# A change to a kernel

A Trainium2 kernel in raw Bass. Each change is traced through the code before it is run; then its result is given, and at the end why.

## The inputs

From the reference program:

~~~python
kernel_name = 'mk_decoder_postln_d2_seqx_r8_83b1b7'
~~~

The reference program's inputs, by name, type and shape:

~~~text
x: float32 [8, 128, 512]
ctx_4096: float32 [8, 128, 512]
L0_attn_Wq: float32 [512, 512]
L0_attn_bq: float32 [512]
L0_attn_Wk: float32 [512, 512]
L0_attn_bk: float32 [512]
L0_attn_Wv: float32 [512, 512]
L0_attn_bv: float32 [512]
L0_attn_Wo: float32 [512, 512]
L0_attn_bo: float32 [512]
L0_ffn_base_W: float32 [512, 512]
L0_ffn_gate_W: float32 [28, 512]
L0_ffn_lora_A: float32 [28, 8, 512]
L0_ffn_lora_B: float32 [28, 512, 8]
L1_attn_Wqkv: float32 [1536, 512]
L1_attn_q_ln_w: float32 [512]
L1_attn_q_ln_b: float32 [512]
L1_attn_k_ln_w: float32 [512]
L1_attn_k_ln_b: float32 [512]
L1_attn_Wout: float32 [512, 512]
L1_xattn_Wq: float32 [1536, 512]
L1_xattn_Wk: float32 [384, 512]
L1_xattn_Wv: float32 [384, 512]
L1_xattn_Wo: float32 [512, 1536]
L1_ffn_A: float32 [8, 16, 512]
L1_ffn_B: float32 [8, 512, 16]
L1_ffn_Wr: float32 [8, 512]
L1_ffn_br: float32 [8]
~~~

## The kernel

This version passes the check below. Parts that the changes do not touch are left out, as marked.

~~~python
from contextlib import ExitStack
import numpy as np
import concourse.bass as bass
from concourse import mybir
F32 = mybir.dt.float32
F32R = mybir.dt.float32r
BF16 = mybir.dt.bfloat16
ALU = mybir.AluOpType
ACT = mybir.ActivationFunctionType
AX = mybir.AxisListType.X
P = 128
B, L, D = 8, 128, 512
KT = D // P
SLOTS = 2
TRIPS = B // SLOTS
LAYERS = 6
H, HD = 32, 16
HT = P // HD
PAD = 2 * HD
GROUPS = P // PAD
STEPS = 4
# ... lines 22 to 27 stand in the diff
XT = 2 * L
TOPK = int(2 * np.log(L))
NE, ER = 28, 8
GH = NE // 2
# ... lines 32 to 35 left out
ARENA, ARENA_END = 16512, 229344
# ... lines 37 to 86 left out
def nth(trip, per_trip, j, before=0):
    return trip * per_trip + (j + before)
def decoder(nc, a, out):
    A0, AC, MOE, A1, XA, FF = range(LAYERS)
# ... lines 91 to 93 left out
    with es:
        place = [ARENA]
# ... lines 96 to 100 left out
        def sem(name):
            return es.enter_context(nc.semaphore(name))
        def per_slot(name):
            return [sem(f"{name}{s}") for s in range(SLOTS)]
        both = range(SLOTS)
# ... lines 106 to 111 left out
        def region(at, k, n, parts=P):
# ... lines 113 to 115 left out
        LOW, HIGH = 0, 16384
# ... lines 117 to 119 left out
        SPARE = HIGH + 6144
# ... lines 121 to 140 left out
        def early(name, shape, at):
            return nc.alloc_sbuf_tensor_at(name, shape, F32, offset=ARENA + 4 * at)
        table = early("table", [P, 12 * P], SPARE + 32 * P)
        (DX, DC, DCS, DO, DOS, DL, I1, I2, E1, E2, O1, O2) = [table[:, i * P:(i + 1) * P] for i in range(12)]
# ... lines 145 to 151 left out
        x_all = sb("x_all", [P, B, D])
        cin = [sb(f"cin{s}", [P, D]) for s in both]
        tank = [sb(f"tank{s}", [P, TANK]) for s in both]
        st = [sb(f"stats{s}", [P, 176]) for s in both]
        lag2 = [early(f"lag2_{s}", [P, KT, 8], SPARE + 44 * P + 32 * s) for s in both]
        gate2 = [early(f"gate2_{s}", [P, 8], SPARE + 44 * P + 64 + 8 * s) for s in both]
# ... lines 158 to 163 stand in the diff
        bank = [[es.enter_context(nc.psum_tensor(f"bank{s}_{i}", [P, 512], F32)) for i in range(4)] for s in both]
# ... lines 165 to 171 stand in the diff
            return tank[s][0:parts, at:at + n]
        vv = [view(0, H * PAD * i, H * PAD) for i in range(2)]
        turnedR, oT, o_sum = view(0, 2048, 1024), view(0, 3072, 512), view(0, 3584, 512)
        nm, nmT = [view(1, 256 + 128 * i, P) for i in range(2)], [view(1, 512 + 128 * i, P, H) for i in range(2)]
        tok = [view(1, 768 + 512 * i, 512) for i in range(2)]
        by_column = [view(1, 1792 + 512 * i, D) for i in range(4)]
        bq_row, bk_row, bv_row, bo_row = by_column
        causal = view(1, 3840, 2 * PAD)
# ... lines 180 to 182 left out
            return vv[s].rearrange("p (h x) -> p h x", x=2 * PAD)[:, :, e * PAD + (1 - e) * HD:e * PAD + (1 - e) * HD + HD]
        def every_other(ap, e):
# ... lines 185 to 197 stand in the diff
        xp = [view(s, 1792, XG * XT) for s in both]
        xpT = [view(s, 2816, XG * XT) for s in both]
        xqT = [region(at, 1, XG * P, XD) for at in (AT_AL, AT_BL)]
        xks = [(xk_split[:, s, 0, :], xk_split[:, s, 1, :]) for s in both]
        places = ([(j * WIDE // P, j * WIDE % P, j, 0, WIDE) for j in range(4)]
                  + [(4 * WIDE // P, j * NARROW, j, WIDE, NARROW) for j in range(4)])
        xq = [cin[s][:, 0:XG * XD] for s in both]
# ... lines 205 to 211 left out
        w_split = sem("w_split")
# ... lines 213 to 239 left out
        max_rows = sem("max_rows")
# ... lines 241 to 243 left out
        pv_psum = per_slot("pv_psum")
        pv_turned = per_slot("pv_turned")
        o_turned = sem("o_turned")
        branch_added = sem("branch_added")
        tables_ready = sem("tables_ready")
        ld_rows = sem("ld_rows")
        o_hi = sem("o_hi")
        o_ready = sem("o_ready")
# ... lines 252 to 259 stand in the diff
        cross_ready = sem("cross_ready")
        corr_psum = sem("corr_psum")
# ... lines 262 to 269 left out
        shift_ready = sem("shift_ready")
        mixture_psum = sem("mixture_psum")
# ... lines 272 to 304 left out
        FREE = len(raw)
        PIECES_A0 = 2 * TRIPS
# ... lines 307 to 348 left out
        def batch(l, b, per=1, j=1):
            return (l * B + b) * per + j
# ... lines 351 to 358 left out
        def x_place(l, b):
            if l == 1 and b < SLOTS:
                return region(SPARE + (RING + b) * 16 * P, KT, P)
            s, x = X_AT[b % RING]
            return hTh[:, :, s, x, :], hTl[:, :, s, x, :]
        START = FIRST + 5
        def during_MOE(trip):
# ... lines 366 to 371 stand in the diff
            return i // STEPS, i % STEPS % 2, i % STEPS // 2
        def mix(trip, y):
# ... lines 374 to 390 left out
        def all_tiles(name, at, k, n, parts=P):
# ... lines 392 to 418 left out
        def _(sp):
            def row(src, b):
                return src[bass.ds(b, 1)].rearrange("b p d -> (b p) d")
            def load_x(b):
                sp.dma_start(x_all[:, b, :], row(a["x"], b)).then_inc(x_loaded[b] if b < SLOTS else x_rest, 16)
            def fetch(pieces, trip, per_trip, before, which):
                for p, (src, n, parts, _, _) in list(enumerate(pieces))[which]:
                    sp.wait_ge(w_split, nth(trip, per_trip, FREE + p - 1, before))
                    sp.dma_start(raw[p % 2][0:parts, 0:n], src).then_inc(raw_loaded[p % 2], 16)
            def load_context(src, b, s):
                sp.dma_start(cin[s][:, :], row(src, b)).then_inc(c_loaded[s], 16)
            def context_used(trip, s):
                sp.wait_ge(xqT_psum[s], nth(trip, XKV, XKV))
            def store(trip, s):
                sp.wait_ge(x_ready[s], seq(trip, FF))
                sp.dma_start(row(out, trip * SLOTS + s), xb(trip, s)).then_inc(stored[s], 16)
            load_x(0)
            sp.dma_start(ident[:, :], a["masks"][:, 0:P]).then_inc(ld_masks, 16)
            sp.dma_start(raw_w0(0), a["w0_q"]).then_inc(ld_w0[0], 16)
            for i, n in enumerate(("bq", "bk")):
                sp.dma_start(by_column[i], a[n].partition_broadcast(P)).then_inc(ld_c, 16)
            sp.dma_start(small[:, :], a["small"]).then_inc(ld_c, 16)
            sp.dma_start(raw_w0(1), a["w0_k"]).then_inc(ld_w0[1], 16)
            sp.dma_start(causal, a["masks"][:, P:]).then_inc(ld_c, 16)
            load_x(1)
            sp.dma_start(raw_w0(2), a["w0_v"]).then_inc(ld_w0[2], 16)
            sp.dma_start(bv_row, a["bv"].partition_broadcast(P)).then_inc(ld_c, 16)
            sp.dma_start(bo_row, a["bo"].partition_broadcast(P)).then_inc(ld_c, 16)
            sp.dma_start(br_row[:, :], a["br"].partition_broadcast(P)).then_inc(ld_c, 16)
            sp.dma_start(raw_w0(3), a["w0_o"]).then_inc(ld_w0[3], 16)
            for b in range(SLOTS, B):
                load_x(b)
            def rows_of_maxima(l, b):
                sp.wait_ge(max_rows, batch(l, b))
                for e in range(2):
                    at = HD * (1 - e)
                    sp.dma_start(qk[b % RING][at:P:PAD, e, :, :], nmT[b % 2][e * H // 2:(e + 1) * H // 2, :]).then_inc(max_loaded[b % 2], 16)
            def extra_rows(l, b):
                sp.wait_ge(qk_rows, batch(l, b, 2, 2))
                for e in range(2):
                    for g in range(GROUPS):
                        at = g * PAD + HD * (1 - e) + 1
                        sp.dma_start(qk[b % RING][at:at + 4, e:e + 3:2, :, :], a["extra"][l, e, g]).then_inc(extra_loaded[b % 2], 16)
            def self_attention(l):
                pieces, before = ((pieces_during_A0, 0), (pieces_during_A1, PIECES_A1))[l]
                fetch(pieces(0), 0, 2, before, slice(0, 2))
                for i in range(FIRST, LAST):
# ... lines 466 to 468 left out
                    if l == 0 and i == STEPS * B - 2:
                        sp.wait_ge(exp_ready, step(0, STEPS * (B - 2) - 1, 2))
                        sp.dma_start(table[:, :], a["dft"]).then_inc(ld_c, 16)
# ... lines 472 to 478 left out
                        extra_rows(l, b + 1)
            for s in both:
# ... lines 481 to 496 stand in the diff
                swapped_rows(b)
                sp.wait_ge(ctx_psum, 2 * b + 2)
                if b + 2 < B:
                    load_context(a["ctx"], b + 2, b % 2)
                else:
# ... lines 502 to 508 stand in the diff
            self_attention(1)
            fetch(pieces_from_A1(), 0, 0, PIECES_XV, slice(2, None))
            for t in range(TRIPS - 1):
                for s in both:
# ... lines 513 to 517 left out
            for s in both:
                sp.wait_ge(stored[s], 16 * TRIPS)
        @block.tensor
        def _(pe):
            mm = nc.tensor.matmul
# ... lines 523 to 540 left out
            def bank_taken(u):
# ... lines 542 to 554 left out
                elif kind == "max":
                    pe.wait_ge(max_rows, batch(l, b))
                else:
                    pe.wait_ge(branch_added, batch(l, b))
# ... lines 559 to 591 left out
            def maxima_turned(l, b):
                u = m_uses[l, "max", b]
                pe.wait_ge(max_ready, step(l, STEPS * b + STEPS - 1, 2))
                bank_taken(u)
                nc.tensor.transpose(m_bank[u % 2][:, 0:P], nm[b % 2], ident[:, :]).then_inc(m_full[u % 2], 1)
# ... lines 597 to 604 left out
            def scores(l, i):
# ... lines 606 to 634 left out
                if scored(j):
                    hide_later(t_bank, 1, order).then_inc(shifted_psum, 1)
            def weigh_values(l, b, e):
                pe.wait_ge(exp_ready, step(l, STEPS * b + 2 * e + 1, 2))
                pe.wait_ge(v_ready, batch(l, b))
                pe.wait_ge(pv_turned[e], batch(l, b, 1, 0))
                for m in range(KT):
                    for g in range(GROUPS):
                        h = HT * m + 2 * g + e
                        ins = mm(r_bank[e][g * PAD:(g + 1) * PAD, m * P:(m + 1) * P], vv[b % 2][:, h * PAD:(h + 1) * PAD],
                                 pT[e][:, g, m * P:(m + 1) * P], start=True, stop=True)
                ins.then_inc(pv_psum[e], 1)
            def attention_out(l, b):
                s, u = O_AT[0], m_uses[l, "o", b]
                pe.wait_ge(o_ready, batch(l, b))
# ... lines 650 to 656 stand in the diff
                w = (w_o0, w_o1)[l]
                for k in range(KT):
                    ins = mm3(m_bank[u % 2][:, :], (hTh[:, k, s, 0, :], hTl[:, k, s, 0, :]), pair(w, ALL, k), k == 0, k == KT - 1)
                ins.then_inc(m_full[u % 2], 1)
            def attention_step(l, i):
                b, r = i // STEPS, i % STEPS
                if of_step(i, "max") is not None:
                    maxima_turned(l, b - 1)
                scores(l, i)
                if r == 1 and 0 <= b - 2 < B:
                    weigh_values(l, b - 2, 1)
                if r == 3 and 0 <= b - 1 < B:
                    weigh_values(l, b - 1, 0)
                if of_step(i, "x") is not None:
                    x_rows_turned(l, b + 2)
                if of_step(i, "o") is not None:
                    attention_out(l, b - 3)
                if of_step(i, "qT") is not None:
                    rows_turned(l, 0, b + 1)
                if of_step(i, "v") is not None:
                    projected(l, "v", b)
                if of_step(i, "kT") is not None:
                    rows_turned(l, 1, b + 1)
                for kind in "qk":
                    if of_step(i, kind) is not None:
                        projected(l, kind, b + 2)
            def x_spectrum(b):
                pe.wait_ge(x_ready[b % 2], seq(b // 2, A0))
                if b == 0:
                    pe.wait_ge(max_ready, step(0, STEPS * B - 1, 2))
                    pe.wait_ge(ld_c, 16 * (EARLY + 1))
                else:
                    pe.wait_ge(ctxf_ready, 2 * b)
                mm(bank[0][2][:, :], DX, x_all[:, b, :], start=True, stop=True).then_inc(xf_psum, 1)
            def even_spectrum(b):
                pe.wait_ge(c_loaded[b % 2], 16 * (b // 2 + 1))
                if b > 0:
                    pe.wait_ge(ctxf_ready, 2 * b - 1)
                mm(bank[0][0][:, :], DC, cin[b % 2][:, :], start=True, stop=True).then_inc(ctx_psum, 1)
            def odd_spectrum(b):
                pe.wait_ge(xf_ready, b + 1)
                mm(bank[0][2][:, :], DO, cin[b % 2][:, :], start=True, stop=True).then_inc(ctx_psum, 1)
# ... lines 699 to 713 stand in the diff
                if b == 0:
                    for e in range(2):
                        pe.wait_ge(pv_turned[e], batch(0, B - 1))
                elif b == B - 1:
# ... lines 718 to 723 left out
            def lag_spectrum(b):
                pe.wait_ge(lagwT_ready, b + 1)
                if b == B - 1:
                    pe.wait_ge(mixture_added, B - 1)
                for i, t in enumerate((DX, DL)):
                    mm(lag_bank[b][i][:, :], t, lagv[b % 2], start=True, stop=True).then_inc(lagf_psum, 1)
            def shifted_sum(b):
                if b == 0:
                    pe.wait_ge(branch_added, batch(0, B - 2))
                elif b == 1:
                    pe.wait_ge(branch_added, batch(0, B - 1))
                else:
                    pe.wait_ge(mixture_added, b - 1)
# ... lines 737 to 743 stand in the diff
                    lag_weights_to_lags(k - 1)
                    lag_spectrum(k - 1)
                if k + 1 < B:
                    correlation(k + 1)
                if k + 2 < B:
                    x_spectrum(k + 2)
                    even_spectrum(k + 2)
                    odd_spectrum(k + 2)
                if k == B - 1:
# ... lines 753 to 759 stand in the diff
                for k in range(KT):
                    ins = mm3(bank[s][0][:, 0:NG], xT(s, k), pair(w_gl, ALL, k), k == 0, k == KT - 1)
# ... lines 762 to 796 left out
            def cross_q(trip, s, g):
                if g == 0:
                    pe.wait_ge(xT_ready[s], turned(trip, XA))
                else:
                    pe.wait_ge(xqk_ready[s], nth(trip, XKV, g))
                    pe.wait_ge(w_split, FREE + PIECES_XQ[g - 1] + KT)
# ... lines 803 to 840 left out
            def cross_out(trip, s, g):
                pe.wait_ge(xo_ready[s], nth(trip, XKV, g + 1))
                pe.wait_ge(w_split, FREE + PIECES_XO[g] + XG * XD // P)
# ... lines 844 to 870 left out
            for i in range(FIRST, DRAIN):
                attention_step(0, i)
            maxima_turned(0, B - 1)
# ... lines 874 to 894 stand in the diff
            pe.wait_ge(lagexp_ready, B)
            pe.wait_ge(w_split, FREE + PIECES_MOE)
            for trip in range(TRIPS):
# ... lines 898 to 908 left out
                if trip == 1:
                    pe.wait_ge(w_split, FREE + PIECES_QKV1)
# ... lines 911 to 914 left out
            pe.wait_ge(exp_ready, step(1, B * STEPS - 1, 2))
# ... lines 916 to 918 left out
            pe.wait_ge(w_split, FREE + PIECES_XV)
            for trip in range(TRIPS):
                each(cross_q, trip, 0)
                pe.wait_ge(w_split, FREE + PIECES_XV + KT)
# ... lines 923 to 940 left out
            pe.wait_ge(w_split, FREE + PIECES_FF)
# ... lines 942 to 945 left out
        def _(act):
            av = nc.scalar.activation
            copy = nc.scalar.copy
            def xT_split(trip, s, y, ahead, b):
                act.wait_ge(xT_psum[s], turned(trip, y, ahead))
                copy(hTh[:, :, s, 1, :], tiles(bank[s][b][:, :])).then_inc(xT_hi[s], 1)
# ... lines 952 to 954 left out
            def split_hi(pieces, p, trip, per_trip, done):
                src, hi, _ = halves(pieces, p)
                act.wait_ge(raw_loaded[p % 2], loaded_piece(p, trip, per_trip, done))
                copy(hi, src).then_inc(w_hi, 1)
# ... lines 959 to 962 left out
            def x_rows_split(l, b):
                u = m_uses[l, "x", b]
                act.wait_ge(m_full[u % 2], u // 2 + 1)
                copy(x_place(l, b)[0], tiles(m_bank[u % 2][:, :])).then_inc(x_rows_hi, 1)
            def first_weights(i):
                act.wait_ge(ld_w0[i], 16)
                for e in range(2):
                    copy(half_w0(i, 0, e), raw_half(i, e)).then_inc(w0_hi, 1)
# ... lines 971 to 981 left out
            def maxima_rows(l, b):
# ... lines 983 to 986 left out
                copy(nmT[b % 2], m_bank[u % 2][0:H, 0:P]).then_inc(max_rows, 1)
            def probs(l, j):
                act.wait_ge(shifted_psum, step(l, j))
                b, rows, e = shared(j)
                if l == 0 and j < STEPS:
                    act.wait_ge(w0_ready, 4)
                if b > 0 or l == 1:
                    act.wait_ge(pv_psum[e], batch(l, b, 1, 0))
                for n in range(2):
# ... lines 996 to 1001 stand in the diff
                b, r = i // STEPS, i % STEPS
                if of_step(i, "max") is not None:
                    maxima_rows(l, b - 1)
                if of_step(i - 1, "kT") is not None:
                    qk_split(l, 1, b + 1)
                if scored(i - LAG):
                    probs(l, i - LAG)
                if of_step(i, "x") is not None and (l, b + 2) != (0, 0):
                    x_rows_split(l, b + 2)
                if r == 3 and 0 <= b - 2 < B:
                    o_split(l, b - 2)
                if of_step(i, "qT") is not None:
                    qk_split(l, 0, b + 1)
                if l == 0 and i in (-3, 0):
                    first_weights(2 + (i == 0))
                if r == 1 and 0 <= b < B:
                    split_hi(pieces(b // 2), b % 2, b // 2, 2, before)
            def x_spectrum(b):
                act.wait_ge(xf_psum, b + 1)
                if b >= 2:
                    act.wait_ge(cross_ready, b - 1)
                copy(xf[b % 2][:, :], bank[0][2][:, :]).then_inc(xf_ready, 1)
            def context_spectrum(b, i):
                act.wait_ge(ctx_psum, 2 * b + i + 1)
# ... lines 1026 to 1034 stand in the diff
                    act.wait_ge(x_biased, B)
                elif b == 1:
                    act.wait_ge(o_ready, batch(0, B - 1))
                for m in range(KT):
                    ins = av(lage[b % 2][:, m * P:(m + 1) * P], corr_bank[b][:, m * P:(m + 1) * P], ACT.Exp,
                             bias=st[b % 2][:, LAGNEG.start + m:LAGNEG.start + m + 1], scale=1.0)
                ins.then_inc(lagexp_ready, 1)
            def lag_weights(b):
                act.wait_ge(lagsum_ready, b + 1)
                for m in range(KT):
                    at = slice(m * P, (m + 1) * P)
                    ins = av(lage[b % 2][:, at], lage[b % 2][:, at], ACT.Copy,
                             scale=st[b % 2][:, LAGSUM.start + m:LAGSUM.start + m + 1])
                ins.then_inc(lagw_ready, 1)
            def lag_weightsT(b):
                act.wait_ge(lagwT_psum, b + 1)
                copy(lagv[b % 2], lag_bank[b][1][:, :]).then_inc(lagwT_ready, 1)
            def lag_spectrum(b):
                for i in range(2):
                    act.wait_ge(lagf_psum, 2 * b + i + 1)
                    if b > 0:
                        act.wait_ge(shift_ready, 2 * (b - 1) + i + 1)
                    copy(lagf[i][:, :], lag_bank[b][i][:, :]).then_inc(lagf_ready, 1)
            def norm_mixture(b):
                s = b % 2
                act.wait_ge(mixture_rstd, 2 * b + 2)
                av(x_all[:, b, :], x_all[:, b, :], ACT.Identity, bias=st[s][:, LAGSHIFT], scale=st[s][:, LAGRSTD]).then_inc(mixture_ready, 1)
# ... lines 1062 to 1080 stand in the diff
                   ).then_inc(mixexp_ready[s], 1)
            def gated_split(trip, s):
                act.wait_ge(mixedT_psum[s], mix(trip, MOE))
                copy(hTh[0:GH * ER, 0:2, s, 0, :], tiles(bank[s][2][0:GH * ER, 0:2 * P], 2)).then_inc(inner_hi[s], 1)
            def context_split(trip, s):
# ... lines 1086 to 1088 left out
                copy(hTh[:, :, s, 0, :], tiles(cin[s][:, :])).then_inc(inner_hi[s], 1)
# ... lines 1090 to 1098 left out
            def cross_kept_values(trip, s, n):
                act.wait_ge(xv_psum[s], nth(trip, 2, n + 1))
                t = 1 - n
                copy(xv[s][:, t * NKV:(t + 1) * NKV], bank[s][3][:, 0:NKV]).then_inc(xv_ready[s], 1)
            def cross_q(trip, s, g):
# ... lines 1104 to 1106 left out
                copy(xq[s], bank[s][2][:, 0:XG * XD]).then_inc(xq_ready[s], 1)
            def cross_split(trip, s, g):
# ... lines 1109 to 1112 left out
                copy(xqT[s][0][:, 0, :], bank[s][2][0:XD, :]).then_inc(xqk_hi[s], 1)
# ... lines 1114 to 1122 left out
            def cross_heads(trip, s, g):
                act.wait_ge(xo_psum[s], nth(trip, XKV, g + 1))
                n = XG * XD // P
                copy(hTh[:, 0:n, s, 0, :], tiles(bank[s][0][:, 0:XG * XD], n)).then_inc(xo_hi[s], 1)
# ... lines 1127 to 1130 left out
            def low_split(trip, s):
                act.wait_ge(mixedT_psum[s], mix(trip, FF))
                copy(hTh[:, 0, s, 0, :], bank[s][2][:, 0:P]).then_inc(inner_hi[s], 1)
# ... lines 1134 to 1144 left out
                first_weights(i)
            for i in range(FIRST, DRAIN + 1):
# ... lines 1147 to 1172 stand in the diff
                each(gated_split, trip)
                if trip + 1 < TRIPS:
                    each(xT_split, trip, MOE, 1, 0)
                close_layer(MOE, trip)
                for i in during_MOE(trip):
                    attention_step(1, i)
# ... lines 1179 to 1203 left out
        def _(pool):
            nc.gpsimd.memset(half[:, :], -0.5).then_inc(consts_ready, 1)
            for i in range(FREE):
                nc.gpsimd.memset(raw[i][:, 0:1], 0.0).then_inc(w_split, 1)
# ... lines 1208 to 1235 left out
            def o_rest(l, b):
                pool.wait_ge(o_hi, batch(l, b))
                nc.gpsimd.tensor_tensor(hTl[:, :, O_AT[0], O_AT[1], :], tiles(o_sum), f32(hTh[:, :, O_AT[0], O_AT[1], :]), ALU.subtract
                                        ).then_inc(o_ready, 1)
            def norm_rows(y, b):
                s, trip = b % 2, b // 2
                pool.wait_ge(ln_var[s], seq(trip, y))
                steps_done(nc.gpsimd.tensor_tensor(st[s][:, RSTD], st[s][:, MV][:, 1:2], half[:, 0:1], ALU.pow))
                nc.gpsimd.tensor_scalar(x_all[:, b, :], x_all[:, b, :], st[s][:, MV][:, 0:1], st[s][:, RSTD], ALU.subtract, ALU.mult
                                        ).then_inc(x_ready[s], 1)
            def attention_step(l, i):
# ... lines 1247 to 1281 left out
            def split_lo(pieces, p, trip, per_trip, done):
                src, hi, lo = halves(pieces, p)
                pool.wait_ge(w_hi, nth(trip, per_trip, p + 1, done))
                nc.gpsimd.tensor_tensor(lo, src, f32(hi), ALU.subtract).then_inc(w_split, 1)
            def split(pieces, p, trip, per_trip, before, alone):
# ... lines 1287 to 1291 left out
                nc.gpsimd.tensor_tensor(lo, src, f32(hi), ALU.subtract).then_inc(w_split, 1)
# ... lines 1293 to 1295 left out
            def piece(p):
                if p == 0:
                    pool.wait_ge(v_ready, B)
                if p in (5, 6):
                    pool.wait_ge(exp_ready, step(0, STEPS * B - 1, 2))
                if p == 2 + 3 * KT:
                    pool.wait_ge(branch_added, batch(0, B - 1))
                if p in HALVED:
                    split_lo(pieces_during_AC(), p, 0, 0, PIECES_A0 - HALVED.start)
                else:
                    split(pieces_during_AC(), p, 0, 0, PIECES_A0, -halved(p))
            def constants_of_AC():
                pool.wait_ge(exp_ready, step(0, STEPS * (B - 2) - 1, 2))
                for s in both:
# ... lines 1310 to 1312 left out
            def rows_without_partner(r):
                if r == 0:
# ... lines 1315 to 1351 stand in the diff
                pool.wait_ge(mixture_var, b + 1)
                nc.gpsimd.tensor_tensor(st[s][:, LAGRSTD], st[s][:, LAGMV][:, 1:2], half[:, 0:1], ALU.pow).then_inc(mixture_rstd, 1)
                pool.wait_ge(mixture_rstd, 2 * b + 1)
                nc.gpsimd.tensor_scalar(st[s][:, LAGSHIFT], st[s][:, LAGMV][:, 0:1], st[s][:, LAGRSTD], -1.0, ALU.mult, ALU.mult
# ... lines 1356 to 1366 stand in the diff
                attention_step(0, i)
# ... lines 1368 to 1388 stand in the diff
            for p in range(B + 3, 2 + 3 * KT):
                piece(p)
            for trip in range(TRIPS):
                if trip == 1:
                    rstd_mixture(B - 1)
# ... lines 1394 to 1414 left out
        def _(dve):
# ... lines 1416 to 1429 left out
            def x_rows_rest(l, b):
# ... lines 1431 to 1433 left out
                v.tensor_tensor(lo, tiles(m_bank[u % 2][:, :]), f32(hi), ALU.subtract).then_inc(x_rows, 1)
# ... lines 1435 to 1441 left out
            def values(l, b):
# ... lines 1443 to 1445 left out
                if b >= 2:
                    dve.wait_ge(pv_psum[0], batch(l, b - 2))
                    dve.wait_ge(pv_psum[1], batch(l, b - 2))
# ... lines 1449 to 1455 left out
            def biased(i, b):
# ... lines 1457 to 1460 left out
                v.tensor_tensor(tok[i], m_bank[u % 2][:, :], by_column[i], ALU.add).then_inc(tok_ready, 1)
            def clipped(i, b):
# ... lines 1463 to 1466 left out
                v.tensor_scalar(tok[i], m_bank[u % 2][:, :], -8.0, 8.0, ALU.max, ALU.min).then_inc(tok_raw, 1)
# ... lines 1468 to 1502 left out
            def add_branch(l, b):
# ... lines 1504 to 1507 left out
                v.tensor_tensor(x_all[:, b, :], m_bank[u % 2][:, :], x_all[:, b, :], ALU.add).then_inc(branch_added, 1)
            def row_moments(l, b):
                s = b % 2
                dve.wait_ge(branch_added, batch(l, b))
# ... lines 1512 to 1515 left out
            def attention_step(l, i):
# ... lines 1517 to 1549 left out
            def top_lags(b):
                dve.wait_ge(corr_psum, b + 1)
                if b == 0:
                    dve.wait_ge(x_biased, B)
                elif b == 1:
                    dve.wait_ge(o_turned, batch(0, B - 1))
# ... lines 1556 to 1585 left out
            def add_mixture(b):
                s = b % 2
                dve.wait_ge(mixture_psum, b + 1)
                v.tensor_tensor(x_all[:, b, :], m_bank[b % 2][:, :], x_all[:, b, :], ALU.add).then_inc(mixture_added, 1)
                dve.wait_ge(mixture_added, b + 1)
                if b >= 2:
                    dve.wait_ge(mixture_ready, b - 1)
                steps_done(AC, 0, v.bn_stats(st[s][:, LAGBN], x_all[:, b, :]))
                steps_done(AC, 0, v.bn_aggr(st[s][:, LAGMV], st[s][:, LAGBN]))
                var = st[s][:, LAGMV][:, 1:2]
                v.tensor_scalar(var, var, EPS, None, ALU.add).then_inc(mixture_var, 1)
# ... lines 1597 to 1604 stand in the diff
                steps_done(MOE, trip, v.tensor_copy(logits[:, 0:NE], bank[s][0][:, 0:NE]))
                hold()
                steps_done(MOE, trip, v.max(st[s][:, TOP2], logits))
                v.tensor_scalar(st[s][:, ONE_A], st[s][:, TOP2][:, 0:1], -1.0, None, ALU.mult).then_inc(mixmax_ready[s], 1)
# ... lines 1609 to 1611 left out
            def gated(trip, s):
# ... lines 1613 to 1618 left out
                v.tensor_tensor(hg[s].rearrange("p (e r) -> p e r", e=NE), bank[s][0][:, NE:NG].rearrange("p (e r) -> p e r", e=NE),
                                e.unsqueeze(2).broadcast_to([P, NE, ER]), ALU.mult).then_inc(mixed_ready[s], 1)
# ... lines 1621 to 1659 left out
            def routes(trip, s):
# ... lines 1661 to 1664 left out
                v.tensor_scalar(st[s][:, ONE_A], st[s][:, ONE_C], -1.0, None, ALU.mult).then_inc(mixmax_ready[s], 1)
            def routed(trip, s):
# ... lines 1667 to 1670 left out
                v.tensor_tensor(low[s].rearrange("p (h r) -> p h r", h=LH), bank[s][0][:, 0:LH * LR].rearrange("p (h r) -> p h r", h=LH),
                                e.unsqueeze(2).broadcast_to([P, LH, LR]), ALU.mult).then_inc(mixed_ready[s], 1)
# ... lines 1673 to 1708 left out
            dve.wait_ge(consts_ready, ONES[0] + 6)
            top_lags(0)
# ... lines 1711 to 1724 stand in the diff
                if trip == 0:
                    add_mixture(B - 2)
                each(gated, trip)
                if trip == 1:
                    add_mixture(B - 1)
# ... lines 1730 to 1793 left out
~~~

## The check

Each version is built for the chip and then run in the instruction-level simulator with its race detector on. The run must end, and the outputs must be finite and agree with the reference within bounds. A version can fail by a data race, a semaphore race, a deadlock, NaN or inf, wrong values, a read of memory that it has not written, or a refusal by the build. The simulator fills memory that was never written with NaN and refuses most reads of bytes that still belong to an earlier tile.

## Change 1, to the kernel above

~~~diff
--- before.py
+++ after.py
@@ -22,6 +22,7 @@
 LAG = 5
 FIRST, LAST = -2 * STEPS, STEPS * B + 11
 RING = 3
+SPEC_AT = (0, 1, 2, 3, 0, 1, 2, 0)
 XH, XKV, XD = 16, 4, 96
 XG = XH // XKV
 WIDE, NARROW = 64, 32
@@ -158,6 +159,7 @@
         gates = [early(f"gates{s}", [P, 3, NE + 8], SPARE + 44 * P + 80 + 112 * s) for s in both]
         qk = [early(f"qk{i}", [P, 4, KT, P], SPARE + i * 16 * P) for i in range(RING)]
         pT = [early(f"pT{e}", [P, GROUPS, KT * P], SPARE + (RING + e) * 16 * P) for e in range(2)]
+        at_hT = place[0]
         hTh = sb("hTh", [P, KT, SLOTS, 2, P], F32R)
         hTl = sb("hTl", [P, KT, SLOTS, 2, P], F32R)
         xk_split = sb("xk_split", [XD, SLOTS, 2, XT], F32R)
@@ -165,7 +167,7 @@
         s_bank, t_bank, r_bank = (bank[0][0], bank[0][2]), (bank[0][3], bank[1][0]), (bank[1][2], bank[1][3])
         m_bank = bank[0][1], bank[1][1]
         lag_bank = [r_bank] * (B - 1) + [m_bank]
-        corr_bank = [m_bank[1]] + [t_bank[b % 2] for b in range(1, B)]
+        corr_bank = [m_bank[0]] + [t_bank[b % 2] for b in range(1, B)]
         def xb(trip, s):
             return x_all[:, trip * SLOTS + s, :]
         def view(s, at, n, parts=P):
@@ -185,13 +187,18 @@
             return ap.rearrange("p (h e d) -> p h e d", e=2, d=HD)[:, :, e, :]
         xf = [early(f"xf{i}", [P, D], SPARE + D * i) for i in range(2)]
         lagf = [early(f"lagf{i}", [P, D], SPARE + 8 * P + D * i) for i in range(2)]
-        shifted = [early(f"shifted{i}", [P, D], SPARE + RING * 16 * P + D * i) for i in range(4)]
+        rows_of_hT = [nc.alloc_sbuf_tensor_at(f"rows_of_hT{i}", [P, D], F32, offset=at_hT + 4 * D * i)[:, :] for i in range(8)]
+        sums_of = [early(f"shifted{i}", [P, D], SPARE + RING * 16 * P + D * i)[:, :] for i in range(4)], rows_of_hT[4:]
+        shifted = [sums_of[b % 2 if b + 1 < B else 0] for b in range(B)]
         spec = [[view(1 - r, D * i, D) for i in range(4)] for r in range(2)]
         spec.append([early(f"spec{i}", [P, D], SPARE + (RING + 1) * 16 * P + D * i)[:, :] for i in range(4)])
-        pr = [[view(1 - s, 2048 + 512 * i, 512) for i in range(2)] for s in both]
+        spec.append(rows_of_hT[0:4])
+        spec = [spec[r] for r in SPEC_AT]
+        pr = [[view(1 - b % 2, 2048 + 512 * i, 512) for i in range(2)] for b in range(B)]
+        pr[1] = sums_of[0][0:2]
         lagv = [view(1 - s, 3072, 512) for s in both]
         lage = [view(1 - s, 3584, 512) for s in both]
-        hg = [view(1, 256 * s, NE * ER) for s in both]
+        hg = [view(0, 256 * s, NE * ER) for s in both]
         low = [view(s, 0, P) for s in both]
         xkT = [view(s, 0, XKV * XT, XD) for s in both]
         xv = [view(s, 1024, 2 * NKV) for s in both]
@@ -252,8 +259,8 @@
         pool_step = sem("pool_step")
         ctx_psum = sem("ctx_psum")
         ctxf_ready = sem("ctxf_ready")
-        even_swapped = [sem(f"even_swapped{r}") for r in range(RING)]
-        odd_swapped = [sem(f"odd_swapped{r}") for r in range(RING)]
+        even_swapped = [sem(f"even_swapped{r}") for r in range(RING + 1)]
+        odd_swapped = [sem(f"odd_swapped{r}") for r in range(RING + 1)]
         zero_rows = sem("zero_rows")
         xf_psum = sem("xf_psum")
         xf_ready = sem("xf_ready")
@@ -366,6 +373,8 @@
             return ((), range(FIRST, FIRST + 3), range(FIRST + 3, START), ())[trip]
         DRAIN = STEPS * B
         HALVED = range(4, 11)
+        def spec_before(b):
+            return [c for c in range(b) if SPEC_AT[c] == SPEC_AT[b]]
         def halved(p):
             return len([q for q in HALVED if q < p])
         def shared(i):
@@ -481,16 +490,16 @@
                 load_context(a["ctx"], s, s)
             self_attention(0)
             def swapped_rows(b):
-                r = b % RING
+                r = SPEC_AT[b]
                 if b == 0:
                     for e in range(2):
                         sp.wait_ge(max_loaded[e], 16 * B)
                 sp.wait_ge(ctxf_ready, 2 * b + 1)
-                sp.dma_start(spec[r][1][1:P // 2, :], spec[r][0][P // 2 + 1:P, :]).then_inc(even_swapped[r], 16)
-                sp.dma_start(spec[r][1][P // 2 + 1:P, :], spec[r][0][1:P // 2, :]).then_inc(even_swapped[r], 16)
+                sp.dma_start(spec[b][1][1:P // 2, :], spec[b][0][P // 2 + 1:P, :]).then_inc(even_swapped[r], 16)
+                sp.dma_start(spec[b][1][P // 2 + 1:P, :], spec[b][0][1:P // 2, :]).then_inc(even_swapped[r], 16)
                 sp.wait_ge(ctxf_ready, 2 * b + 2)
-                sp.dma_start(spec[r][3][0:P // 2, :], spec[r][2][P // 2:P, :]).then_inc(odd_swapped[r], 16)
-                sp.dma_start(spec[r][3][P // 2:P, :], spec[r][2][0:P // 2, :]).then_inc(odd_swapped[r], 16)
+                sp.dma_start(spec[b][3][0:P // 2, :], spec[b][2][P // 2:P, :]).then_inc(odd_swapped[r], 16)
+                sp.dma_start(spec[b][3][P // 2:P, :], spec[b][2][0:P // 2, :]).then_inc(odd_swapped[r], 16)
             pieces = pieces_during_AC()
             fetch(pieces, 0, 0, PIECES_A0, slice(0, 2))
             for b in range(B):
@@ -502,7 +511,7 @@
                     load_context(a["ctxT"], b % 2, b % 2)
                 fetch(pieces, 0, 0, PIECES_A0, slice(b + 2, b + 3))
             fetch(pieces, 0, 0, PIECES_A0, slice(B + 2, B + 4))
-            sp.wait_ge(shift_ready, 2 * (B - 1))
+            sp.wait_ge(shift_ready, 2 * B)
             for i, n in enumerate(("qw", "qb", "kw", "kb")):
                 sp.dma_start(by_column[i], a[n].partition_broadcast(P)).then_inc(ld_rows, 16)
             fetch(pieces, 0, 0, PIECES_A0, slice(B + 4, None))
@@ -650,7 +659,7 @@
                 bank_taken(u)
                 if l == 0 and b == 0:
                     pe.wait_ge(w0_ready, 8)
-                if l == 0 and b == B - 1:
+                if l == 0 and b == B - 2:
                     pe.wait_ge(lagexp_ready, 1)
                 if l == 1 and b == 0:
                     pe.wait_ge(w_split, FREE + PIECES_A1)
@@ -699,15 +708,15 @@
             def correlation(b):
                 pe.wait_ge(cross_ready, b + 1)
                 if b == 0:
-                    pe.wait_ge(branch_added, batch(0, B - 3))
+                    pe.wait_ge(max_rows, batch(0, B - 1))
                 elif b <= 2:
                     pe.wait_ge(exp_ready, step(0, STEPS * B - 1, 2))
                 else:
                     pe.wait_ge(lagexp_ready, b - 1)
                 for m in range(KT):
                     at = slice(m * P, (m + 1) * P)
-                    mm(corr_bank[b][:, at], pr[b % 2][0][:, at], I1, start=True, stop=False)
-                    ins = mm(corr_bank[b][:, at], pr[b % 2][1][:, at], I2, start=False, stop=True)
+                    mm(corr_bank[b][:, at], pr[b][0][:, at], I1, start=True, stop=False)
+                    ins = mm(corr_bank[b][:, at], pr[b][1][:, at], I2, start=False, stop=True)
                 ins.then_inc(corr_psum, 1)
             def lag_weights_to_lags(b):
                 pe.wait_ge(lagw_ready, b + 1)
@@ -737,7 +746,7 @@
                 for i, t in enumerate((E1, E2, O1, O2)):
                     if i % 2 == 0:
                         pe.wait_ge(shift_ready, 2 * b + i // 2 + 1)
-                    ins = mm(m_bank[b % 2][:, :], t, shifted[i][:, :], start=i == 0, stop=i == 3)
+                    ins = mm(m_bank[b % 2][:, :], t, shifted[b][i], start=i == 0, stop=i == 3)
                 ins.then_inc(mixture_psum, 1)
             def mixture_period(k):
                 if k > 0:
@@ -753,7 +762,9 @@
                     pe.wait_ge(ctxf_ready, 2 * B)
                     pe.wait_ge(lagf_ready, 2 * (B - 1))
                     each(x_to_features, 0, MOE, 0, 2)
-                if k > 0:
+                if 2 <= k < B - 1:
+                    shifted_sum(k - 2)
+                if k >= B - 2:
                     shifted_sum(k - 1)
             def gates_and_rank(trip, s):
                 pe.wait_ge(xT_ready[s], turned(trip, MOE))
@@ -874,21 +885,24 @@
             scores(0, DRAIN)
             x_spectrum(0)
             even_spectrum(0)
+            odd_spectrum(0)
             scores(0, DRAIN + 1)
             weigh_values(0, B - 2, 1)
-            attention_out(0, B - 3)
-            scores(0, DRAIN + 2)
-            scores(0, DRAIN + 3)
-            weigh_values(0, B - 1, 0)
-            odd_spectrum(0)
-            correlation(0)
-            scores(0, DRAIN + 4)
             x_spectrum(1)
             even_spectrum(1)
+            scores(0, DRAIN + 2)
+            attention_out(0, B - 3)
+            correlation(0)
+            scores(0, DRAIN + 3)
+            odd_spectrum(1)
+            scores(0, DRAIN + 4)
+            weigh_values(0, B - 1, 0)
+            weigh_values(0, B - 1, 1)
+            correlation(1)
             attention_out(0, B - 2)
-            weigh_values(0, B - 1, 1)
-            odd_spectrum(1)
-            mixture_period(0)
+            x_spectrum(2)
+            even_spectrum(2)
+            odd_spectrum(2)
             attention_out(0, B - 1)
             for k in range(1, B):
                 mixture_period(k)
@@ -996,6 +1010,8 @@
                     av(pT[e][:, 2 * rows + n, :], t_bank[n][:, :], ACT.Exp).then_inc(exp_ready, 1)
             def o_split(l, b):
                 act.wait_ge(o_turned, batch(l, b))
+                if l == 0 and b >= B - 2:
+                    act.wait_ge(branch_added, batch(0, b - 1))
                 copy(hTh[:, :, O_AT[0], O_AT[1], :], tiles(o_sum)).then_inc(o_hi, 1)
             def attention_step(l, i):
                 pieces, before = ((pieces_during_A0, 0), (pieces_during_A1, PIECES_A1))[l]
@@ -1026,9 +1042,11 @@
                 if b == 1:
                     for e in range(2):
                         act.wait_ge(pv_psum[e], batch(0, B - 2 + i))
-                elif b >= RING:
-                    act.wait_ge(shift_ready, 2 * (b - RING) + i + 1)
-                copy(spec[b % RING][2 * i], bank[0][2 * i][:, :]).then_inc(ctxf_ready, 1)
+                if b == 3:
+                    act.wait_ge(branch_added, batch(0, B - 1))
+                for c in spec_before(b)[-1:]:
+                    act.wait_ge(shift_ready, 2 * c + i + 1)
+                copy(spec[b][2 * i], bank[0][2 * i][:, :]).then_inc(ctxf_ready, 1)
             def lag_exp(b):
                 act.wait_ge(lagtop_ready, b + 1)
                 if b == 0:
@@ -1062,19 +1080,17 @@
             def piece_hi(p):
                 split_hi(pieces_during_AC(), p, 0, 0, PIECES_A0)
             def mixture_period(k):
-                if k > 0:
-                    lag_weights(k - 1)
-                    lag_weightsT(k - 1)
-                    if k + 1 < B:
-                        context_spectrum(k + 1, 1)
-                    lag_exp(k)
-                    lag_spectrum(k - 1)
-                    piece_hi(k + 3)
+                lag_weights(k - 1)
+                lag_weightsT(k - 1)
+                lag_exp(k)
+                lag_spectrum(k - 1)
                 if k + 2 < B:
                     x_spectrum(k + 2)
-                    context_spectrum(k + 2, 0)
-                if k >= 3:
-                    norm_mixture(k - 3)
+                    for i in range(2):
+                        context_spectrum(k + 2, i)
+                if k >= 4:
+                    norm_mixture(k - 4)
+                piece_hi(k + 3)
             def gate_exp(trip, s):
                 act.wait_ge(mixmax_ready[s], mix(trip, MOE))
                 av(gates[s][:, 2, 0:NE], gates[s][:, 0, 0:NE], ACT.Exp, bias=st[s][:, ONE_A], scale=1.0
@@ -1147,26 +1163,31 @@
                 attention_step(0, i)
             x_spectrum(0)
             context_spectrum(0, 0)
-            for i in range(DRAIN + 1, DRAIN + 4):
-                attention_step(0, i)
+            probs(0, STEPS * B - 4)
             context_spectrum(0, 1)
-            attention_step(0, DRAIN + 4)
             x_spectrum(1)
             context_spectrum(1, 0)
+            probs(0, STEPS * B - 3)
+            o_split(0, B - 2)
+            probs(0, STEPS * B - 2)
+            probs(0, STEPS * B - 1)
             lag_exp(0)
             context_spectrum(1, 1)
-            for i in range(DRAIN + 5, LAST):
-                attention_step(0, i)
-            for k in range(B):
+            o_split(0, B - 1)
+            x_spectrum(2)
+            for i in range(2):
+                context_spectrum(2, i)
+            for k in range(1, B):
                 mixture_period(k)
             each(xT_split, 0, MOE, 0, 2)
             lag_weights(B - 1)
-            norm_mixture(B - 3)
+            norm_mixture(B - 4)
             for trip in range(TRIPS):
                 each(gate_exp, trip)
                 if trip == 0:
                     lag_weightsT(B - 1)
                     lag_spectrum(B - 1)
+                    norm_mixture(B - 3)
                     norm_mixture(B - 2)
                 if trip == 1:
                     norm_mixture(B - 1)
@@ -1315,37 +1336,48 @@
                     pool.wait_ge(consts_ready, ONES[0] + 6)
                     for e in range(2):
                         pool.wait_ge(max_loaded[e], 16 * B)
-                else:
-                    pool.wait_ge(o_ready, batch(0, B - 1))
+                elif r == 1:
+                    pool.wait_ge(cross_ready, 1)
+                    for e in range(2):
+                        pool.wait_ge(pv_psum[e], batch(0, B - 2))
+                elif r == 2:
+                    pool.wait_ge(w_split, FREE + PIECES_A0 + 4)
                     for e in range(2):
                         pool.wait_ge(pv_psum[e], batch(0, B - 1))
+                else:
+                    pool.wait_ge(w_split, FREE + PIECES_A0 + 5)
+                    pool.wait_ge(branch_added, batch(0, B - 1))
                 for n, at in enumerate((0, P // 2)):
                     nc.gpsimd.memset(spec[r][1][at:at + 1, :], 0.0).then_inc(zero_rows, 1)
                     pool.wait_ge(zero_rows, 2 * r + n + 1)
             def cross_products(b):
                 pool.wait_ge(xf_ready, b + 1)
                 pool.wait_ge(ctxf_ready, 2 * b + 1)
-                pool.wait_ge(even_swapped[b % RING], 32 * (b // RING + 1))
+                pool.wait_ge(even_swapped[SPEC_AT[b]], 32 * (len(spec_before(b)) + 1))
                 if b == 0:
                     pool.wait_ge(v_ready, B)
                 elif b == 1:
-                    pool.wait_ge(o_turned, batch(0, B - 1))
+                    pool.wait_ge(pv_psum[0], batch(0, B - 1))
                 else:
                     pool.wait_ge(corr_psum, b - 1)
-                nc.gpsimd.tensor_tensor(pr[b % 2][0], xf[b % 2][:, :], spec[b % RING][0], ALU.mult)
-                nc.gpsimd.tensor_tensor(pr[b % 2][1], xf[b % 2][:, :], spec[b % RING][1], ALU.mult).then_inc(cross_ready, 1)
+                if b == 3:
+                    pool.wait_ge(o_turned, batch(0, B - 1))
+                nc.gpsimd.tensor_tensor(pr[b][0], xf[b % 2][:, :], spec[b][0], ALU.mult)
+                nc.gpsimd.tensor_tensor(pr[b][1], xf[b % 2][:, :], spec[b][1], ALU.mult).then_inc(cross_ready, 1)
             def shift_products(b):
                 for i in range(2):
                     pool.wait_ge(lagf_ready, 2 * b + i + 1)
                     if i == 1:
                         pool.wait_ge(ctxf_ready, 2 * b + 2)
-                        pool.wait_ge(odd_swapped[b % RING], 32 * (b // RING + 1))
+                        pool.wait_ge(odd_swapped[SPEC_AT[b]], 32 * (len(spec_before(b)) + 1))
                     elif b == 0:
-                        pool.wait_ge(pv_psum[0], batch(0, B - 1))
+                        pool.wait_ge(corr_psum, 2)
+                    elif b == 1:
+                        pool.wait_ge(branch_added, batch(0, B - 1))
                     else:
-                        pool.wait_ge(mixture_psum, b)
-                    nc.gpsimd.tensor_tensor(shifted[2 * i][:, :], lagf[i][:, :], spec[b % RING][2 * i], ALU.mult)
-                    nc.gpsimd.tensor_tensor(shifted[2 * i + 1][:, :], lagf[i][:, :], spec[b % RING][2 * i + 1], ALU.mult
+                        pool.wait_ge(mixture_psum, b - 1 + b // (B - 1))
+                    nc.gpsimd.tensor_tensor(shifted[b][2 * i], lagf[i][:, :], spec[b][2 * i], ALU.mult)
+                    nc.gpsimd.tensor_tensor(shifted[b][2 * i + 1], lagf[i][:, :], spec[b][2 * i + 1], ALU.mult
                                             ).then_inc(shift_ready, 1)
             def rstd_mixture(b):
                 s = b % 2
@@ -1356,11 +1388,13 @@
                                         ).then_inc(mixture_rstd, 1)
             def mixture_period(k):
                 if k + 1 < B:
+                    if k < 3:
+                        rows_without_partner(k + 1)
                     cross_products(k + 1)
-                if k >= 3:
-                    rstd_mixture(k - 3)
+                if k >= 4:
+                    rstd_mixture(k - 4)
+                shift_products(k - 1)
                 piece(k + 3)
-                shift_products(k - 1)
             ones_and_values()
             pool.wait_ge(ld_c, 16 * EARLY)
             for i in range(FIRST, DRAIN + 2):
@@ -1368,21 +1402,21 @@
             constants_of_AC()
             rows_without_partner(0)
             cross_products(0)
+            rows_without_partner(1)
             o_rest(0, B - 2)
             norm_rows(A0, B - 3)
+            cross_products(1)
             piece(0)
             piece(1)
             o_rest(0, B - 1)
-            for r in range(1, RING):
-                rows_without_partner(r)
-            cross_products(1)
-            norm_rows(A0, B - 2)
             piece(2)
             piece(3)
+            norm_rows(A0, B - 2)
             mixture_period(1)
             norm_rows(A0, B - 1)
             for k in range(2, B):
                 mixture_period(k)
+            rstd_mixture(B - 4)
             rstd_mixture(B - 3)
             shift_products(B - 1)
             rstd_mixture(B - 2)
@@ -1597,8 +1631,8 @@
             def mixture_period(k):
                 top_lags(k)
                 lag_sums(k)
-                if k >= 2:
-                    add_mixture(k - 2)
+                if k >= 3:
+                    add_mixture(k - 3)
             def top_gates(trip, s):
                 dve.wait_ge(mix_psum[s], mix(trip, MOE))
                 logits = gates[s][:, 0, :]
@@ -1711,14 +1745,15 @@
             sums_turned(0, B - 1)
             lag_sums(0)
             weighed(0, B - 1)
+            top_lags(1)
             add_branch(0, B - 2)
             row_moments(0, B - 2)
-            top_lags(1)
             lag_sums(1)
             add_branch(0, B - 1)
             row_moments(0, B - 1)
             for k in range(2, B):
                 mixture_period(k)
+            add_mixture(B - 3)
             each(xT_split, 0, MOE, 0, 2)
             for trip in range(TRIPS):
                 each(top_gates, trip)
~~~

### Trace

1. The diff, in order.
 - `SPEC_AT` maps batches to four spectrum places.
 - `at_hT` and `rows_of_hT` lay F32 rows over hTh (0..3) and hTl (4..7).
 - `corr_bank[0]` goes from m_bank[1] to m_bank[0].
 - `shifted` alternates pT[0] and hTl; `spec` and `pr` become per batch; `pr[1]` sits in pT[0]; `hg` moves from tank1 to tank0.
 - The swapped semaphores grow to four, and `spec_before` is added.
 - SP: the swaps follow `SPEC_AT`; the `by_column` load waits for `shift_ready` 16.
 - PE: the `attention_out` wait moves to b=6, `correlation(0)` waits on `max_rows`, `shifted_sum` lags by two, and the drain is reordered.
 - ACT: `o_split` and `context_spectrum` waits, new period order.
 - Pool: `rows_without_partner`, product waits, new order.
 - DVE: `top_lags(1)` earlier, `add_mixture` lags by three.

2. Sizes. hTh holds 4·2·2·128 = 2048 words = 8192 bytes per partition, and `offset=at_hT + 4 * D * i` steps 2048 bytes. Rows 0..3 are therefore hTh, and rows 4..7 are hTl if `sb` packs them; the allocator's lines are left out. No space is added. Each `pT[e]` is also 2048 words, four D rows.

3. Does `correlation(0)` collide in m_bank[0]? The old lagexp wait guarded o(7) in m_bank[1], so o(6) is in bank 0, o(5) in bank 1, and the turn of maximum 7, which precedes o(5), in bank 0. Its reader increments `max_rows`; the new wait is `batch(0, 7)` = 8. o(6) then waits for `lagexp_ready` 1, which follows `lagtop_ready`, so both readers are done. The bank is safe.

4. Does the drain deadlock?
 - PE `x_spectrum(1)` needs ctxf 2. ACT gives it after `probs(28)`, which needs the shifted scores of step 33, issued before it (28 + LAG).
 - ACT `o_split(6)` needs `branch_added` 6, hence o(5). PE reaches o(5) after step 34; `probs(29)` asks for nothing later.
 - `correlation(0)` needs `cross_products(0)`, which needs only xf 1, ctxf 1, the even swap and `v_ready`.
 - ACT `lag_exp(0)` follows `probs(31)`; DVE runs `top_lags(0)` before `sums_turned(0,7)`.
 - `context_spectrum(1,1)` wants `pv_psum` 8; both final `weigh_values` precede `correlation(1)` on PE.
 - `correlation(1)` needs `cross_products(1)`, behind `o_rest(6)` and `norm_rows(5)`, both fed already.
 - `o_split(7)` wants `branch_added` 7: DVE passes `weighed(7)`, then `top_lags(1)` on corr 2, then `add_branch(6)`. PE runs o(6) right after `correlation(1)`. No cycle.
 - PE `odd_spectrum(2)` needs xf 3, which ACT gives after `o_split(7)`; o(7) follows, then period 1. `context_spectrum(3)` wants `branch_added` 8, met by o(7).

5. The products' memory. `cross_products(1)` writes pT[0] after `pv_psum[0]` 8, the last read of pT[0]. `shift_products(0)` overwrites it after corr 2, which has read `pr[1]`. `pr[2]` waits for corr 1. `pr[3]` lies on turnedR; corr 2 and `o_turned` 8 cover it. `pr[5]` waits for corr 4, past the read of `pr[3]`.

6. `shifted`. b=1 writes hTl after `branch_added` 8, when o(7) has read it. b=2 waits for `mixture_psum` 1 (sum 0), b=5 for 4 (sum 3), b=6 for 5 (sum 4). For b=7, 7−1+1 = 7 means sum(6), which used the same pT[0]. Each names the previous reader of its place.

7. `spec` places. Batches 4, 5, 6, 7 follow 0, 1, 2, 4; ACT waits for `2 * c + i + 1`, and that increment follows both products of that half. For b=7, even_swapped[0] must reach 32·3 = 96, the third use. Batch 3 in hTh waits for `branch_added` 8. Batch 2 in pT[1]: PE issues its even spectrum after weigh(7,1), and the Trainium skill states that matmuls start and complete in program order. Rows 0 and 64 are zeroed once per place and the swaps touch only 1..63 and 65..127, so the zeros persist. Row waits: r=2 wants four pieces, r=3 five; Pool has done 0..3, then piece 4 in period 1.

8. Later periods. PE sums: k=2..6 gives 0..4, k=6 adds 5, k=7 gives 6: no gap. sum(5) needs `mixture_added` 4, from DVE period 6. sum(6) needs 5, from DVE period 7. Pool `rstd_mixture(3)` in period 7 needs var 4, from DVE period 6. DVE `add_mixture(6)` needs `mixture_ready` 5; ACT runs `norm_mixture(4)` before trip 0. `add_mixture(7)` needs 6, given by norm(5) in trip 0, whose rstd precedes `shift_products(7)`. Context 7 in ACT period 5 needs shift(4), fed by the `lag_spectrum(4)` issued just ahead.

9. Do the layer's new users of hT overwrite live data? DVE `xT_split` follows `add_mixture(5)`, so sum(5) has read hTl. ACT `xT_split` waits on a turn that PE issues after sum(5); spec[3] was last read by shift(3). Closed.

10. Does `shift_ready` 16 stall SP against MOE? Pieces from 12 on are fetched after it, but Pool already splits 11 and up only after `shift_products(7)`, in both versions. PE's `PIECES_MOE` wait therefore must lie below that. The load into tank1 1792.. overlaps spec[0] of batch 7, so 16 is the fitting count.

11. `top_lags(1)` formerly followed `o_rest(7)` through cross(1); now it does not. Could it overwrite o_sum? lage[1] lies on o_sum, and `lag_exp(1)` has its own `o_ready` 8 wait. `top_lags(1)` waits for `o_turned` 8, which fits scratch on oT (lagv[1]); its body is left out.

12. `hg` in tank0 0..479 overlaps spec[1], last used by batch 5. DVE passes `add_mixture(6)` (`mixture_psum` 7) before `gated`, so shift(5) is done. It also overlaps vv[0] of layer 1; values run from i ≥ 0, after the MOE steps (−8..−4). The lines that set layer 1's ones are left out.

13. Forecast: every printed chain closes. The riskiest new access is `shifted` and `spec[3]` on hT, closed by the `branch_added, batch(0, B - 1)` waits. What remains open is in unseen lines: the scratch of `top_lags` and layer 1's ones against `hg`, either of which would be a data race. A pass is expected.

Verdict before the run: it passes the check (chance of passing: 73 in 100).

### Result

The version deadlocked.

~~~text
DeadlockException: Deadlock detected!
simulate(): machine quiescent with 6 timeline(s) still parked — deadlock:
  Core 0: SP waits for PL, PL waits for SP.
  Core 0: SP is stuck at I-255 (DMACopy, kernel.py:436): w_split (Sem111) is 10 and must be >= 11. PL I-9677 (TensorTensor, kernel.py:1313) would add 1, but comes 5 instructions after I-9669, where PL is stuck; 55 more instructions would add to it.
  Core 0: PL is stuck at I-9669 (EventSemaphore, just before kernel.py:1365): even_swapped1 (Sem170) is 0 and must be >= 32. SP I-257 (DMACopy, kernel.py:498) would add 16, but comes 1 instruction after I-255, where SP is stuck; 3 more instructions would add to it.
  Core 0: DVE is stuck at I-10761 (EventSemaphore, just before kernel.py:1596): corr_psum (Sem181) is 1 and must be >= 2. PE I-2594 (Matmult, kernel.py:719) would add 1, but comes 8 instructions after I-2586, where PE is stuck; 6 more instructions would add to it.
  Core 0: PE is stuck at I-2586 (EventSemaphore, just before kernel.py:718): cross_ready (Sem180) is 1 and must be >= 2. PL I-9671 (TensorTensor, kernel.py:1366) would add 1, but comes 2 instructions after I-9669, where PL is stuck; 6 more instructions would add to it.
  Core 0: ACT is stuck at I-8388 (TensorCopy, kernel.py:1015): branch_added (Sem161) is 6 and must be >= 7. DVE I-10787 (TensorTensor, kernel.py:1542) would add 1, but comes 20 instructions after I-10761, where DVE is stuck; 9 more instructions would add to it.
~~~

## Trying a fix

The first two parked lines form a cycle between SP and Pool; the PE, DVE and ACT lines hang from it. SP stands in `fetch`, whose wait is `nth(trip, per_trip, FREE + p - 1, before)`. With `PIECES_A0` = 8, and FREE likely 2, the wanted 11 means p = 2, and the value 10 means that no piece of this layer is split. That fetch ends SP's turn b = 0, so it precedes `swapped_rows(1)`, the only source of the first 32 on even_swapped1. Pool stands in `cross_products(1)`, which waits for that 32. The change set it in front of `piece(0)`, whose split is SP's eleventh count.

With SP's order kept, a repair must split piece 0 before Pool waits for swap 1. Moving only `piece(0)` back leaves SP's order alone. Piece 1 may follow, because fetch 3 comes after swap 1. In later periods `cross_products(k + 1)` needs pieces up to k, and k + 2 are done.

~~~diff
--- before.py
+++ after.py
@@ -1406,6 +1406,6 @@
             o_rest(0, B - 2)
             norm_rows(A0, B - 3)
+            piece(0)
             cross_products(1)
-            piece(0)
             piece(1)
             o_rest(0, B - 1)
~~~

Piece 0 is fetched before SP's loop and waits for `v_ready`, so its split gives count 11. SP then issues swap 1, Pool multiplies, and PE, DVE and ACT resume; fetch 3 gets piece 1 right after. The old version also split piece 0 before `cross_products(1)`, so the order adds no new overlap there. The later periods close on a recount. Left open are races hidden so far: `hg` in tank0 against layer 1, and the rows over hT. Chance of passing: 69 in 100.

The patched version passed the check.

The pass confirms the cycle and shows none behind it; the run was in the simulator, not on a chip. The patch cures the fault: `w_split` gets its count before Pool waits for the swap. It gives up a small part of the change, since `cross_products(1)` again follows the split of piece 0, but stays ahead of `piece(1)` and `o_rest(0, B - 1)`.

## Why change 1 failed

The rule comes from the code: each queue runs in order, so a wait that stands ahead of an increment can close a cycle through another queue. Before the change, `piece(0)` stood ahead of `cross_products(1)` on Pool, and its operands do not depend on the swap. The same waits would hang a chip (not run); the Trainium skill's page on debugging hangs names unsatisfiable semaphore waits as a cause.

The trace in hindsight. Step 4 went wrong. It says `correlation(1)` needs `cross_products(1)`, "behind `o_rest(6)` and `norm_rows(5)`, both fed already", and its next bullet ends "No cycle". It listed what stood ahead of the call but not the call's own waits, and SP was left out of the queues it walked. The diff also showed the old order, with `piece(0)` ahead of the product.

Step 7 counted even_swapped for b=7 but not who could issue the swaps of b=1. Step 10 examined the SP fetches only from piece 12 on. Step 13's "every printed chain closes" is therefore false. The data races it left open, in `top_lags` and `hg`, sit on lines that the patched version keeps, and the check passed there.

To carry over. When a change moves a call ahead of another on one queue, list the moved call's own waits and follow each to the queue that issues its increment, including any wait ahead of that issue that the overtaken call must satisfy; walk the DMA-issuing queue too.
